# A change to a kernel

A Trainium2 kernel in Tile. Each change is traced through the code before it is run; then its result is given, and at the end why.

## The inputs

From the reference program:

~~~python
kernel_name = 'mk_cond_seq_d2_seqx_r2_c563f6'
~~~

The reference program's inputs, by name, type and shape:

~~~text
x: float32 [8, 512, 512]
cond_2048: float32 [8, 1024]
mask_BxSx1_fk1: float32 [8, 512, 1]
mask_BxS_ff1: float32 [8, 512]
L0_cond_ln_w: float32 [512]
L0_cond_ln_b: float32 [512]
L0_cond_Wq: float32 [512, 512]
L0_cond_bq: float32 [512]
L0_cond_Wk: float32 [512, 512]
L0_cond_bk: float32 [512]
L0_cond_Wv: float32 [512, 512]
L0_cond_bv: float32 [512]
L0_cond_W_emb: float32 [1024, 1024]
L0_cond_b_emb: float32 [1024]
L0_cond_ln2_w: float32 [512]
L0_cond_ln2_b: float32 [512]
L0_cond_W_out: float32 [512, 512]
L0_cond_b_out: float32 [512]
L1_cond_norm_w: float32 [512]
L1_cond_norm_b: float32 [512]
L1_cond_q_w: float32 [512, 512]
L1_cond_q_b: float32 [512]
L1_cond_k_w: float32 [512, 512]
L1_cond_k_b: float32 [512]
L1_cond_v_w: float32 [512, 512]
L1_cond_v_b: float32 [512]
L1_cond_emb_w: float32 [1024, 1024]
L1_cond_emb_b: float32 [1024]
L1_cond_sb_norm_w: float32 [512]
L1_cond_sb_norm_b: float32 [512]
L1_cond_out_w: float32 [512, 512]
L1_cond_out_b: float32 [512]
~~~

## The kernel

This version passes the check below.

~~~python
from contextlib import ExitStack
from itertools import chain, islice
import concourse.bass as bass
import concourse.tile as tile
from concourse import mybir
from concourse.masks import make_identity
from concourse._compat import with_exitstack
F32 = mybir.dt.float32
F32R = mybir.dt.float32r
AF = mybir.ActivationFunctionType
ALU = mybir.AluOpType
AX = mybir.AxisListType
B, S, D, TE = 8, 512, 512, 1024
P = 128
NC = S // P
ND = D // P
EPS = 1e-5
MASK = 1.0e6
MM = 216
TR = 107
COL = {}
_n = 0
VECS = (("ln_w", 4), ("ln_b", 4), ("ln2_w", 4), ("ln2_b", 4), ("b_emb", 8))
for _l in ("L0", "L1"):
    for _k, _w in VECS + (("mask", 32),):
        COL[_l, _k] = _n
        _n += _w
@with_exitstack
def kernel_body(ctx: ExitStack, tc: tile.TileContext, x, cond, mask0, mask1, w0, w1, out):
    nc = tc.nc
    layers = {"L0": w0, "L1": w1}
    masks = {"L0": mask0, "L1": mask1}
    const = ctx.enter_context(tc.tile_pool(name="const", bufs=1))
    wp = ctx.enter_context(tc.tile_pool(name="wp", bufs=1))
    sb = ctx.enter_context(tc.tile_pool(name="sb", bufs=2))
    sm = ctx.enter_context(tc.tile_pool(name="sm", bufs=2))
    ps = ctx.enter_context(tc.tile_pool(name="ps", bufs=2, space=bass.MemoryType.PSUM))
    dr = ctx.enter_context(tc.tile_pool(name="dr", bufs=1, space=bass.MemoryType.DRAM))
    BUFS = {"xc": 4, "xT": 16, "v": 6, "A": 11, "hl": 2, "yT": 4, "y": 3, "aux": 1, "stk": 4, "z": 1}
    BANKS = {"mm": 2, "S": 2, "ST": 2, "a": 1, "d": 1}
    def big(tag, name, dtype=F32, shape=(P, 512)):
        return sb.tile(list(shape), dtype, name=name, tag=tag, bufs=BUFS[tag])
    def bank(tag, name, parts=P):
        return ps.tile([parts, 512], F32, name=name, tag=tag, bufs=BANKS[tag])
    def mm_bank(name):
        return bank("mm", name)
    def chunk(i):
        return slice(i * P, (i + 1) * P)
    full = slice(0, 512)
    ident = const.tile([P, P], F32, name="ident")
    make_identity(nc, ident)
    mhalf = const.tile([P, NC], F32, name="mhalf")
    nc.gpsimd.memset(mhalf, -0.5)
    cols = const.tile([P, 112], F32, name="cols")
    def prep_cols(l, queue):
        rows = big("y", f"rows{l}", shape=(56, P))
        base = COL[l, "ln_w"]
        for k, n in VECS:
            r = COL[l, k] - base
            queue.dma_start(rows[r : r + n, :], layers[l][k].rearrange("(r c) -> r c", c=P))
        queue.dma_start(rows[24:56, :], masks[l].rearrange("b (c p) -> (b c) p", p=P))
        cps = mm_bank(f"cps{l}")
        nc.tensor.transpose(cps[:, :56], rows, ident[:56, :56])
        nc.vector.tensor_copy(cols[:, base : base + 56], cps[:, :56])
    def col(l, k, i):
        c = COL[l, k] + i
        return cols[:, c : c + 1]
    sel = const.tile([P, 2, P], F32R, name="sel")
    nc.gpsimd.memset(sel.bitcast(F32), 0.0)
    nc.gpsimd.memset(sel[0:2, 0].bitcast(F32), 1.0)
    nc.gpsimd.memset(sel[64:66, 1].bitcast(F32), 1.0)
    selq, selv = sel[:, 0, :], sel[:, 1, :]
    sel8 = const.tile([P, 8], F32, name="sel8")
    nc.vector.tensor_reduce(
        sel8, ident.rearrange("p (c b) -> p b c", c=4)[:, 0:8, :], AX.X, ALU.add
    )
    eg = const.tile([P, 4, 32], F32, name="eg")
    nc.gpsimd.memset(eg, 0.0)
    for g in range(4):
        nc.gpsimd.memset(eg[:, g, g : g + 1], 1.0)
    mbd = {}
    def prep_mask(l):
        mrow = big("hl", f"mrow{l}", shape=(B, 512))
        (nc.scalar if l == "L0" else nc.sync).dma_start(mrow, masks[l])
        nc.gpsimd.tensor_scalar(mrow, mrow, -1.0, MASK, ALU.add, ALU.mult)
        mhl = big("hl", f"mhl{l}", F32R, (B, 2, 512))
        nc.gpsimd.tensor_scalar(mhl[:, 0, :], mrow, 1.0, 0.0, ALU.mult, ALU.add)
        nc.gpsimd.tensor_tensor(mhl[:, 1, :], mrow, mhl[:, 0, :].bitcast(F32), ALU.subtract)
        mbd[l] = dr.tile([B, 2, 512], F32, name=f"mbd{l}")
        nc.gpsimd.dma_start(mbd[l], mhl.bitcast(F32))
    W = {"L0": {}, "L1": {}}
    def load_w(l, k):
        raw = big("stk", f"raw{l}{k}", shape=(P, ND, 512))
        for j in range(ND):
            nc.sync.dma_start(raw[:, j, :], layers[l][k][chunk(j), :])
        W[l]["raw" + k] = raw
    def split_w(l, k):
        raw = W[l]["raw" + k]
        W[l][k] = ([], [])
        for j in range(ND):
            hi = wp.tile([P, 512], F32R, name=f"{l}{k}h{j}", tag=f"{k}h{j}")
            lo = wp.tile([P, 512], F32R, name=f"{l}{k}l{j}", tag=f"{k}l{j}")
            if k == "Wo":
                nc.scalar.copy(hi, raw[:, j, :])
                nc.vector.tensor_tensor(lo, raw[:, j, :], hi.bitcast(F32), ALU.subtract)
            else:
                sc = col(l, "ln_w", j)
                nc.scalar.activation(hi, raw[:, j, :], AF.Copy, scale=sc)
                nc.vector.scalar_tensor_tensor(
                    lo, raw[:, j, :], sc, hi.bitcast(F32), ALU.mult, ALU.subtract
                )
            W[l][k][0].append(hi)
            W[l][k][1].append(lo)
    ROW = {"Wq": 0, "Wk": 32, "Wv": 64}
    def bias_begin(l, queue):
        w = layers[l]
        lnb32 = big("y", f"lnb32{l}", shape=(P, ND, 32))
        nc.gpsimd.memset(lnb32, 0.0)
        c = COL[l, "ln_b"]
        nc.vector.tensor_copy(lnb32[:, :, 0], cols[:, c : c + ND])
        bf = big("y", f"bf{l}", shape=(96, 512))
        nc.gpsimd.memset(bf, 0.0)
        for k, r in ROW.items():
            queue.dma_start(bf[r : r + 1, :], w["b" + k[1]].unsqueeze(0))
        W[l]["lnb32"], W[l]["bf"], W[l]["bps"] = lnb32, bf, bank("a", f"bps{l}", 96)
    def bias_fold(l, k):
        r = slice(ROW[k], ROW[k] + 32)
        bps, bf = W[l]["bps"], W[l]["bf"]
        for j in range(ND):
            nc.tensor.matmul(
                bps[r, :], W[l]["lnb32"][:, j, :], W[l]["raw" + k][:, j, :], start=(j == 0), stop=(j == ND - 1)
            )
        nc.vector.tensor_tensor(bf[r], bps[r], bf[r], ALU.add)
    def bias_rows_begin(l):
        bhl = const.tile([P, 512], F32R, name=f"bhl{l}", tag="bhl")
        nc.gpsimd.memset(bhl.bitcast(F32), 0.0)
        nc.gpsimd.memset(bhl[96:98].bitcast(F32), 1.0)
        W[l]["bhl"] = bhl
        W[l]["blo"] = big("y", f"blo{l}", F32R, (96, 512))
    def bias_rows(l, k):
        r = slice(ROW[k], ROW[k] + 32)
        bf, bhl, blo = W[l]["bf"], W[l]["bhl"], W[l]["blo"]
        nc.vector.tensor_copy(bhl[r], bf[r])
        nc.vector.tensor_tensor(blo[r], bf[r], bhl[r].bitcast(F32), ALU.subtract)
        nc.gpsimd.dma_start(
            bhl[ROW[k] + 1 : ROW[k] + 2].bitcast(F32), blo[ROW[k] : ROW[k] + 1].bitcast(F32)
        )
    def bias_cols(l):
        bt = bank("S", "bt")
        bf = W[l]["bf"]
        for g in range(4):
            nc.tensor.transpose(bt[:, 96 * g : 96 * g + 96], bf[:, chunk(g)], ident[:96, :96])
        bc = const.tile([P, 4, 2], F32, name="bcol")
        nc.vector.tensor_copy(
            bc, bt[:, 0:384].rearrange("p (g c e) -> p g c e", g=4, c=3)[:, :, 0:2, 0]
        )
        W[l]["bcol"] = bc
    def load_bo(l):
        bo = const.tile([P, 512], F32, name=f"bo{l}", tag="bo")
        nc.sync.dma_start(bo, layers[l]["bo"].partition_broadcast(P))
        W[l]["bo"] = bo
    silT = const.tile([P, 8, 32], F32, name="silT")
    def prep_cond():
        cs = big("hl", "cs", shape=(B, TE))
        nc.scalar.dma_start(cs, cond)
        nc.scalar.activation(cs, cs, AF.Silu)
        cp = mm_bank("cp")
        for kb in range(8):
            nc.tensor.transpose(cp[:, 8 * kb : 8 * kb + 8], cs[:, chunk(kb)], ident[:8, :8])
        nc.gpsimd.memset(silT, 0.0)
        nc.vector.tensor_copy(silT[:, :, 0:8], cp[:, 0:64].rearrange("p (k b) -> p k b", k=8))
    def prep_emb(l):
        ssb = []
        for h in range(2):
            ep = mm_bank(f"ep{l}{h}")
            for t in range(2):
                raw = big("stk", f"we{l}{h}{t}", shape=(P, 4, 512))
                nc.sync.dma_start(
                    raw,
                    layers[l]["W_emb"][512 * t : 512 * t + 512, 512 * h : 512 * h + 512].rearrange(
                        "(k p) e -> p k e", p=P
                    ),
                )
                for cg in range(4):
                    nc.tensor.matmul(
                        ep[32 * cg : 32 * cg + 32, :], silT[:, 4 * t + cg, :], raw[:, cg, :],
                        start=(t == 0), stop=(t == 1),
                    )
            ev = big("y", f"ev{l}{h}")
            nc.vector.tensor_copy(ev, ep)
            sp = mm_bank(f"sp{l}{h}")
            for j in range(ND):
                nc.tensor.matmul(sp[:, 8 * j : 8 * j + 8], ev[:, chunk(j)], sel8, start=True, stop=True)
            t = const.tile([P, ND, 8], F32, name=f"emb{l}{h}")
            for j in range(ND):
                nc.vector.tensor_scalar(
                    t[:, j, :], sp[:, 8 * j : 8 * j + 8], col(l, "b_emb", 4 * h + j), None, ALU.add
                )
            ssb.append(t)
        sc = const.tile([P, ND, 8], F32, name=f"sc{l}")
        sh = const.tile([P, ND, 8], F32, name=f"sh{l}")
        nc.vector.tensor_scalar(ssb[0], ssb[0], 1.0, None, ALU.add)
        for j in range(ND):
            nc.vector.tensor_scalar(sc[:, j, :], ssb[0][:, j, :], col(l, "ln2_w", j), None, ALU.mult)
            nc.vector.scalar_tensor_tensor(
                sh[:, j, :], ssb[0][:, j, :], col(l, "ln2_b", j), ssb[1][:, j, :], ALU.mult, ALU.add
            )
        for t in (sc, sh):
            nc.vector.tensor_scalar(t, t, 0.5, None, ALU.mult)
        W[l]["sc"], W[l]["sh"] = sc, sh
    def normalize(srcs, tag, dve=False):
        s = tag[0]
        mv = sm.tile([P, NC, 2], F32, name=f"mv{tag}", tag="mv" + s)
        for c in range(NC):
            st = sm.tile([P, 6], F32, name=f"st{tag}{c}", tag="st" + s)
            nc.vector.bn_stats(st, srcs[c])
            nc.vector.bn_aggr(mv[:, c, :], st)
        ve = sm.tile([P, NC], F32, name=f"ve{tag}", tag="ve" + s)
        nc.gpsimd.tensor_scalar(ve, mv[:, :, 1], 1.0, EPS, ALU.mult, ALU.add)
        rstd = sm.tile([P, NC], F32, name=f"rs{tag}", tag="rs" + s)
        nc.gpsimd.tensor_tensor(rstd, ve, mhalf, ALU.pow)
        if not dve:
            nm = sm.tile([P, NC], F32, name=f"nm{tag}", tag="nm" + s)
            nc.gpsimd.tensor_scalar(nm, mv[:, :, 0], -1.0, 0.0, ALU.mult, ALU.add)
        for c in range(NC):
            if dve:
                nc.vector.tensor_scalar(
                    srcs[c], srcs[c], mv[:, c, 0:1], rstd[:, c : c + 1], ALU.subtract, ALU.mult
                )
                continue
            nc.gpsimd.tensor_scalar(
                srcs[c], srcs[c], nm[:, c : c + 1], rstd[:, c : c + 1], ALU.add, ALU.mult
            )
    st = {}
    def load_x(l, b, src, dve=False):
        xs = []
        for c in range(NC):
            xt = big("xc", f"x{l}{b}{c}")
            nc.sync.dma_start(xt, src[chunk(c), :])
            xs.append(xt)
        normalize(xs, f"f{l}{b}", dve)
        st[l, "xs", b] = xs
    def run(gen):
        for _ in gen:
            pass
    def mix(a, b, na, nb):
        a, b = iter(a), iter(b)
        live = [True, True]
        while any(live):
            for i, (g, n) in enumerate(((a, na), (b, nb))):
                for _ in range(n):
                    c = next(g, None)
                    if c is None:
                        live[i] = False
                        break
                    yield c
    def transpose_x(l, b, tag="mm"):
        xs = st.pop((l, "xs", b))
        hi, lo = [], []
        for j in range(ND):
            tp = bank(tag, f"xp{l}{b}{j}")
            for c in range(NC):
                nc.tensor.transpose(tp[:, chunk(c)], xs[c][:, chunk(j)], ident)
                yield TR
            h = big("xT", f"xh{l}{b}{j}", F32R)
            o = big("xT", f"xl{l}{b}{j}", F32R)
            nc.scalar.copy(h, tp)
            nc.vector.tensor_tensor(o, tp, h.bitcast(F32), ALU.subtract)
            hi.append(h)
            lo.append(o)
        st[l, "xT", b] = (hi, lo)
    def project(pt, left, right, lsl, rsl, extra=None):
        n = 3 * ND + (extra is not None)
        i = 0
        for a, r in ((0, 0), (0, 1), (1, 0)):
            for j in range(ND):
                nc.tensor.matmul(
                    pt, left[a][j][:, lsl], right[r][j][:, rsl], start=(i == 0), stop=(i == n - 1)
                )
                i += 1
                yield MM
        if extra is not None:
            nc.tensor.matmul(pt, extra[0], extra[1], start=False, stop=True)
            yield MM
    def values(l, b):
        vs = []
        for c in range(NC):
            vp = mm_bank(f"vp{l}{b}{c}")
            yield from project(vp, st[l, "xT", b], W[l]["Wv"], chunk(c), full, (selv, W[l]["bhl"]))
            t = big("v", f"v{l}{b}{c}")
            nc.scalar.activation(t, vp, AF.Copy, scale=col(l, "mask", 4 * b + c))
            vs.append(t)
        st[l, "v", b] = vs
    def hidden(l, b, tag="mm"):
        ys = st.pop((l, "ys", b))
        sc, sh = W[l]["sc"], W[l]["sh"]
        hh, hl = [], []
        for j in range(ND):
            tp = bank(tag, f"hp{l}{b}{j}")
            for c in range(NC):
                nc.tensor.transpose(tp[:, chunk(c)], ys[c][:, chunk(j)], ident)
                yield TR
            h = big("xT", f"hh{l}{b}{j}", F32R)
            o = big("xT", f"hl{l}{b}{j}", F32R)
            f = big("y", f"sl{l}{b}{j}")
            z = big("z", f"z{l}{b}{j}")
            scj, shj = sc[:, j, b : b + 1], sh[:, j, b : b + 1]
            nc.scalar.activation(f, tp, AF.Tanh, bias=shj, scale=scj)
            nc.vector.tensor_scalar(z, tp, scj, shj, ALU.mult, ALU.add)
            nc.vector.scalar_tensor_tensor(f, f, 1.0, z, ALU.add, ALU.mult)
            nc.vector.tensor_copy(h, f)
            nc.vector.tensor_tensor(o, f, h.bitcast(F32), ALU.subtract)
            hh.append(h)
            hl.append(o)
        st[l, "h", b] = (hh, hl)
    def output(l, b, res, dst):
        h = st.pop((l, "h", b))
        for c in range(NC):
            xr = big("y", f"xr{l}{b}{c}")
            nc.sync.dma_start(xr, res[chunk(c), :])
            nc.gpsimd.tensor_tensor(xr, xr, W[l]["bo"], ALU.add)
            op = mm_bank(f"op{l}{b}{c}")
            yield from project(op, h, W[l]["Wo"], chunk(c), full)
            nc.vector.tensor_tensor(xr, xr, op, ALU.add)
            nc.sync.dma_start(dst[chunk(c), :], xr)
    x1 = [dr.tile([S, D], F32, name=f"x1_{b}") for b in range(B)]
    def l0_k(b):
        kr = big("hl", f"kr{b}", F32R)
        nc.gpsimd.memset(kr.bitcast(F32), 0.0)
        nc.gpsimd.memset(kr[32:34].bitcast(F32), 1.0)
        nc.gpsimd.dma_start(kr[96:98].bitcast(F32), mbd["L0"][b])
        ks = sm.tile([P, 4], F32, name=f"ks{b}", tag="ks")
        ke = []
        for i in range(4):
            kp = mm_bank(f"kp{b}{i}")
            yield from project(kp, W["L0"]["Wk"], st["L0", "xT", b], chunk(i), full, (W["L0"]["bhl"][:, chunk(i)], kr))
            nm = sm.tile([P, 1], F32, name=f"km{b}{i}", tag="km")
            nc.vector.tensor_reduce(nm, kp, AX.X, ALU.max, negate=True)
            t = big("A", f"ke{b}{i}")
            nc.scalar.activation(t, kp, AF.Exp, bias=nm, accum_out=ks[:, i : i + 1])
            ke.append(t)
        rk = sm.tile([P, 4], F32, name=f"rk{b}", tag="rk")
        nc.vector.reciprocal(rk, ks)
        st["ke", b], st["rk", b] = ke, rk
    def l0_kn(b):
        ke = st.pop(("ke", b))
        kn = []
        for c in range(NC):
            tp = bank("S", f"kt{b}{c}")
            for i in range(4):
                nc.tensor.transpose(tp[:, chunk(i)], ke[i][:, chunk(c)], ident)
                yield TR
            t = big("A", f"kn{b}{c}")
            nc.scalar.copy(t, tp)
            kn.append(t)
        st["kn", b] = kn
    def l0_att(b):
        kn, vs, rk = st.pop(("kn", b)), st.pop(("L0", "v", b)), st.pop(("rk", b))
        at = bank("a", f"at{b}")
        for i in range(4):
            for c in range(NC):
                for u in range(2):
                    h = slice(P * i + 64 * u, P * i + 64 * u + 64)
                    nc.tensor.matmul(
                        at[64 * u : 64 * u + 64, 64 * i : 64 * i + 64],
                        kn[c][:, h],
                        vs[c][:, h],
                        start=(c == 0),
                        stop=(c == NC - 1),
                    )
        ab = big("hl", f"ab{b}", shape=(P, 4, 130))
        nc.gpsimd.memset(ab, 0.0)
        nc.gpsimd.memset(ab[0:64, :, 128:129], 1.0)
        nc.gpsimd.memset(ab[64:128, :, 129:130], 1.0)
        at4 = at[:, 0:256].rearrange("p (i e) -> p i e", i=4)
        for u in range(2):
            r = slice(64 * u, 64 * u + 64)
            nc.vector.tensor_tensor(
                ab[r, :, r], at4[r], rk[r].unsqueeze(2).broadcast_to([64, 4, 64]), ALU.mult
            )
        st["ab", b] = ab
    def l0_q(b):
        qe = []
        for c in range(NC):
            qp = mm_bank(f"qp{b}{c}")
            yield from project(qp, st["L0", "xT", b], W["L0"]["Wq"], chunk(c), full, (selq, W["L0"]["bhl"]))
            q3 = qp.rearrange("p (h d) -> p h d", h=8)
            qm = sm.tile([P, 8], F32, name=f"qm{b}{c}", tag="qm")
            nc.vector.tensor_reduce(qm, q3, AX.X, ALU.max)
            t = big("A", f"qe{b}{c}")
            nc.vector.tensor_tensor(
                t.rearrange("p (h d) -> p h d", h=8), q3, qm.unsqueeze(2).broadcast_to([P, 8, 64]), ALU.subtract
            )
            nc.scalar.activation(t, t, AF.Exp)
            qe.append(t)
        st["qe", b] = qe
    def l0_y(b):
        qe, ab = st.pop(("qe", b)), st.pop(("ab", b))
        qt = []
        for i in range(4):
            tp = bank("S", f"qt{b}{i}")
            for c in range(NC):
                nc.tensor.transpose(tp[:, chunk(c)], qe[c][:, chunk(i)], ident)
                yield TR
            t = big("yT", f"qT{b}{i}")
            nc.scalar.copy(t, tp)
            qt.append(t)
        ys = []
        for c in range(NC):
            y = big("xT", f"yL0{b}{c}")
            for hf in range(2):
                yp = bank("ST", f"yp{b}{c}{hf}")
                for u in range(2):
                    i = 2 * hf + u
                    nc.tensor.matmul(
                        yp[:, 130 * u : 130 * u + 130], qt[i][:, chunk(c)], ab[:, i, :], start=True, stop=True
                    )
                    yield MM
                y3 = yp[:, 0:260].rearrange("p (u e) -> p u e", u=2)
                rd = sm.tile([P, 2, 2], F32, name=f"rd{b}{c}{hf}", tag="rd")
                nc.vector.reciprocal(rd, y3[:, :, 128:130])
                nc.vector.tensor_tensor(
                    y[:, 256 * hf : 256 * hf + 256].rearrange("p (u h d) -> p u h d", u=2, h=2),
                    y3[:, :, 0:128].rearrange("p u (h d) -> p u h d", h=2),
                    rd.unsqueeze(3).broadcast_to([P, 2, 2, 64]),
                    ALU.mult,
                )
            ys.append(y)
        normalize(ys, f"bL0{b}")
        st["L0", "ys", b] = ys
    qst, kst = [], []
    kc = const.tile([8, 4], F32, name="kc")
    nc.vector.tensor_reduce(kc, ident[0:8, 0:8].rearrange("p (j t) -> p j t", t=2), AX.X, ALU.add)
    def l1_init(i):
        q = big("stk", f"qst{i}", F32R, (106, 4, 512))
        k = big("stk", f"kst{i}", F32R, (106, 4, 512))
        nc.gpsimd.memset(q[96:98].bitcast(F32), 1.0)
        for j in range(4):
            t = big("y", f"kc{i}{j}", F32R, (8, 512))
            nc.vector.tensor_copy(t, kc[:, j : j + 1].broadcast_to([8, 512]))
            nc.sync.dma_start(k[98:106, j, :].bitcast(F32), t.bitcast(F32))
        qst.append(q)
        kst.append(k)
    def l1_qk(G):
        b, g = divmod(G, 4)
        for k, bi in (("Wk", 1), ("Wq", 0)):
            pp = mm_bank(f"pp{k}{G}")
            yield from project(pp, W["L1"][k], st["L1", "xT", b], chunk(g), full)
            hl = big("hl", f"hl{k}{G}", F32R, (P, 2, 512))
            bias = W["L1"]["bcol"][:, g, bi : bi + 1]
            nc.scalar.activation(hl[:, 0, :], pp, AF.Identity, bias=bias)
            nc.vector.scalar_tensor_tensor(
                hl[:, 1, :], pp, bias, hl[:, 0, :].bitcast(F32), ALU.add, ALU.subtract
            )
            n = 98 if k == "Wk" else 96
            d = dr.tile([n, 4, 512], F32, name=f"d{k}{G}", tag=f"d{k}", bufs=8)
            order = (0, 1, 0) if k == "Wq" else (0, 0, 1)
            for i, o in enumerate(order):
                nc.sync.dma_start(
                    d[32 * i : 32 * i + 32].rearrange("p j n -> j p n"), hl[:, o, :].bitcast(F32)
                )
            if k == "Wk":
                nc.sync.dma_start(d[96:98], mbd["L1"][b].unsqueeze(1).broadcast_to([2, 4, 512]))
            st["d", k, G] = d
    def l1_stack(G):
        nc.sync.dma_start(kst[G % 2][0:98].bitcast(F32), st.pop(("d", "Wk", G)))
        nc.sync.dma_start(qst[G % 2][0:96].bitcast(F32), st.pop(("d", "Wq", G)))
    def l1_max(G):
        q, k = qst[G % 2], kst[G % 2]
        nm = sm.tile([P, NC, 4], F32, name=f"nm{G}", tag="nm4")
        for c in range(NC):
            for j in range(4):
                sp = bank("S", f"s{G}{c}{j}")
                nc.tensor.matmul(sp, q[0:98, j, chunk(c)], k[0:98, j, :], start=True, stop=True)
                nc.vector.tensor_reduce(nm[:, c, j : j + 1], sp, AX.X, ALU.max, negate=True)
                yield
        mi = sm.tile([P, NC, 4, 2], F32R, name=f"mi{G}", tag="mi")
        nc.vector.tensor_copy(mi[:, :, :, 0], nm)
        nc.vector.tensor_tensor(mi[:, :, :, 1], nm, mi[:, :, :, 0].bitcast(F32), ALU.subtract)
        mp = bank("S", f"mp{G}", 32)
        nc.tensor.transpose(mp[:, :P], mi.bitcast(F32).rearrange("p c j t -> p (c j t)"), ident)
        aux = big("aux", f"aux{G}", F32R, (32, P))
        nc.scalar.copy(aux, mp[:, :P])
        for c in range(NC):
            nc.sync.dma_start(
                q[98:106, :, chunk(c)].bitcast(F32),
                aux[8 * c : 8 * c + 8].bitcast(F32).unsqueeze(1).broadcast_to([8, 4, P]),
            )
    def l1_att(G):
        b, g = divmod(G, 4)
        q, k = qst[G % 2], kst[G % 2]
        if g == 0:
            st["den", b] = bank("d", f"den{b}")
            st["yT", b] = []
        st["yp", G] = bank("a", f"yT{G}")
        st["acc", G] = []
        for m in range(NC):
            cur = []
            for j in range(4):
                sp = bank("ST", f"t{G}{m}{j}")
                nc.tensor.matmul(sp, k[:, j, chunk(m)], q[:, j, :], start=True, stop=True)
                e = big("A", f"e{G}{m}{j}")
                nc.scalar.activation(e, sp, AF.Exp)
                cur.append(e)
                if j == 1 and m > 0:
                    l1_av(G, m - 1)
                yield
            st["e", G, m] = cur
    def l1_av(G, m):
        b, g = divmod(G, 4)
        es, yp = st.pop(("e", G, m)), st["yp", G]
        for j in range(4):
            h = 4 * g + j
            nc.tensor.matmul(
                yp[32 * j : 32 * j + 32, :],
                st["L1", "v", b][m][:, 32 * h : 32 * h + 32],
                es[j],
                start=(m == 0),
                stop=(m == NC - 1),
            )
        acc = st["acc", G]
        if m == 0:
            acc.extend(es)
        else:
            for j in range(4):
                eng = nc.vector if m == NC - 1 or (m == NC - 2 and j < 2) else nc.gpsimd
                eng.tensor_tensor(acc[j], acc[j], es[j], ALU.add)
        if m == NC - 1:
            t = big("yT", f"yTs{G}")
            nc.vector.tensor_copy(t, st.pop(("yp", G)))
            st["yT", b].append(t)
    def l1_den(G):
        b, g = divmod(G, 4)
        den = st["den", b]
        acc = st.pop(("acc", G))
        for j in range(4):
            nc.tensor.matmul(
                den[32 * j : 32 * j + 32, :], eg[:, g, :], acc[j], start=(g == 0), stop=(g == 3)
            )
    def l1_y(b):
        dn = big("y", f"dn{b}")
        nc.scalar.copy(dn, st.pop(("den", b)))
        dp = mm_bank(f"dp{b}")
        for c in range(NC):
            nc.tensor.transpose(dp[:, chunk(c)], dn[:, chunk(c)], ident)
            yield TR
        rd = sm.tile([P, NC, 4, 4], F32, name=f"rdd{b}", tag="rdd")
        d4 = dp.rearrange("p (c j r) -> p c j r", c=4, j=4)
        for c in range(NC):
            nc.vector.reciprocal(rd[:, c].rearrange("p g j -> p j g"), d4[:, c, :, 0:4])
        yT = st.pop(("yT", b))
        ys = []
        for c in range(NC):
            tp = mm_bank(f"yt{b}{c}")
            for g in range(4):
                nc.tensor.transpose(tp[:, chunk(g)], yT[g][:, chunk(c)], ident)
                yield TR
            y = big("xT", f"yL1{b}{c}")
            nc.vector.tensor_tensor(
                y.rearrange("p (h d) -> p h d", h=16),
                tp.rearrange("p (h d) -> p h d", h=16),
                rd[:, c].rearrange("p g j -> p (g j)").unsqueeze(2).broadcast_to([P, 16, 32]),
                ALU.mult,
            )
            ys.append(y)
        normalize(ys, f"bL1{b}")
        st["L1", "ys", b] = ys
    prep_cols("L0", nc.scalar)
    bias_begin("L0", nc.scalar)
    bias_rows_begin("L0")
    load_x("L0", 0, x[0], dve=True)
    for k in ("Wk", "Wv", "Wq"):
        load_w("L0", k)
    prep_mask("L0")
    split_w("L0", "Wk")
    bias_fold("L0", "Wk")
    bias_rows("L0", "Wk")
    run(transpose_x("L0", 0, "S"))
    for k in ("Wv", "Wq"):
        bias_fold("L0", k)
        bias_rows("L0", k)
    load_x("L0", 1, x[1])
    load_w("L0", "Wo")
    split_w("L0", "Wv")
    split_w("L0", "Wq")
    prep_cond()
    for b in range(B + 1):
        last = b == B
        if last:
            first, second = chain(l1_qk(0), l1_qk(1)), chain(l1_qk(2), l1_qk(3))
        else:
            first, second = l0_k(b), values("L0", b)
        if b == 0:
            run(first)
            run(second)
            run(l0_kn(b))
            split_w("L0", "Wo")
            load_bo("L0")
        else:
            run(mix(l0_y(b - 1), first, 4, 6))
            if last:
                l1_init(0)
                l1_stack(0)
            run(islice(second, 26 if not last else 24))
            run(mix(hidden("L0", b - 1, "S"), second, 4, 7))
            tail = output("L0", b - 1, x[b - 1], x1[b - 1])
            if not last:
                run(mix(l0_kn(b), tail, 4, 12))
            else:
                load_x("L1", 1, x1[1])
                tail = mix(values("L1", 0), tail, 13, 12)
                run(mix(l1_max(0), tail, 1, 6))
        if last:
            break
        if b == B - 1:
            load_x("L1", 0, x1[0])
        elif b > 0:
            load_x("L0", b + 1, x[b + 1])
        l0_att(b)
        if b == 0:
            prep_emb("L0")
        if b == B - 2:
            for k in ("Wk", "Wv", "Wq", "Wo"):
                load_w("L1", k)
        if b == B - 1:
            bias_begin("L1", nc.sync)
            split_w("L1", "Wk")
            bias_fold("L1", "Wk")
            split_w("L1", "Wv")
            bias_fold("L1", "Wv")
            bias_fold("L1", "Wq")
            bias_cols("L1")
        nxt = transpose_x("L1", 0, "S") if b == B - 1 else transpose_x("L0", b + 1, "S")
        run(mix(nxt, l0_q(b), 4, 13))
        if b == B - 1:
            split_w("L1", "Wq")
            bias_rows_begin("L1")
            bias_rows("L1", "Wv")
        if b == 1:
            prep_cols("L1", nc.sync)
            prep_mask("L1")
            prep_emb("L1")
    split_w("L1", "Wo")
    load_bo("L1")
    l1_init(1)
    l1_stack(1)
    def filler(b):
        n = b + 1
        if n == B:
            l1_den(4 * b - 1)
            yield from l1_y(b - 1)
            yield from hidden("L1", b - 1)
            yield from output("L1", b - 1, x1[b - 1], out[b - 1])
            return
        if b == 0:
            yield from transpose_x("L1", n)
        yield from l1_qk(4 * n)
        if b > 0:
            l1_den(4 * b - 1)
            yield from mix(l1_y(b - 1), l1_qk(4 * n + 1), 4, 5)
            yield from l1_qk(4 * n + 2)
            yield from mix(hidden("L1", b - 1), l1_qk(4 * n + 3), 4, 6)
            yield from output("L1", b - 1, x1[b - 1], out[b - 1])
        else:
            for g in range(1, 4):
                yield from l1_qk(4 * n + g)
        if n + 1 < B:
            yield from mix(transpose_x("L1", n + 1), values("L1", n), 4, 13)
        else:
            yield from values("L1", n)
    NG = 4 * B
    LEAD = 3
    for b in range(B):
        n = b + 1
        if n + 1 < B:
            load_x("L1", n + 1, x1[n + 1])
        fill = filler(b)
        pre = 0.3 if n < B else 0.0
        total = (1.0 * (b > 0) * (20 * TR + 16 * TR + 48 * MM) + (n < B) * (16 * TR + 148 * MM)) / 4
        for g in range(4):
            G = 4 * b + g
            state = [0.0]
            def pump(cost):
                state[0] += cost
                while state[0] > 0:
                    c = next(fill, None)
                    if c is None:
                        break
                    state[0] -= c
            if G > 0:
                l1_av(G - 1, NC - 1)
            pump(pre * total)
            mx = l1_max(G + 1) if G + 1 < NG else iter(())
            for i, _ in enumerate(l1_att(G)):
                if i >= LEAD:
                    next(mx, None)
                    if i % 4 == 3:
                        next(mx, None)
                if i == 5 and g > 0:
                    l1_den(G - 1)
                pump((1 - pre) * total / 16)
            run(mx)
            if G + 2 < NG:
                l1_stack(G + 2)
        run(fill)
    l1_av(NG - 1, NC - 1)
    l1_den(NG - 1)
    run(l1_y(B - 1))
    run(hidden("L1", B - 1))
    run(output("L1", B - 1, x1[B - 1], out[B - 1]))
_L0 = (("ln_w", "ln_w"), ("ln_b", "ln_b"), ("Wq", "Wq"), ("bq", "bq"), ("Wk", "Wk"), ("bk", "bk"),
       ("Wv", "Wv"), ("bv", "bv"), ("W_emb", "W_emb"), ("b_emb", "b_emb"), ("ln2_w", "ln2_w"),
       ("ln2_b", "ln2_b"), ("Wo", "W_out"), ("bo", "b_out"))
_L1 = (("ln_w", "norm_w"), ("ln_b", "norm_b"), ("Wq", "q_w"), ("bq", "q_b"), ("Wk", "k_w"), ("bk", "k_b"),
       ("Wv", "v_w"), ("bv", "v_b"), ("W_emb", "emb_w"), ("b_emb", "emb_b"), ("ln2_w", "sb_norm_w"),
       ("ln2_b", "sb_norm_b"), ("Wo", "out_w"), ("bo", "out_b"))
def kernel(**inputs):
    import numpy as _np
    import concourse.bacc as _bacc
    import concourse.tile as _tile
    from concourse import mybir as _mybir
    from concourse.bass_utils import run_bass_kernel_spmd as _run
    nc = _bacc.Bacc("TRN2", target_bir_lowering=False, num_devices=1)
    arrays = {}
    def arg(name, shape=None):
        a = _np.ascontiguousarray(inputs[name])
        if shape is not None:
            a = a.reshape(shape)
        arrays[f"in_{name}"] = a
        return nc.dram_tensor(f"in_{name}", a.shape, _mybir.dt.from_np(a.dtype), kind="ExternalInput").ap()
    x = arg("x")
    cond = arg("cond_2048")
    m0 = arg("mask_BxSx1_fk1", (B, S))
    m1 = arg("mask_BxS_ff1")
    w0 = {k: arg("L0_cond_" + n) for k, n in _L0}
    w1 = {k: arg("L1_cond_" + n) for k, n in _L1}
    out = nc.dram_tensor("out_0", (B, S, D), F32, kind="ExternalOutput").ap()
    with _tile.TileContext(nc) as tc:
        kernel_body(tc, x, cond, m0, m1, w0, w1, out)
    r = _run(nc, [arrays], core_ids=[0])
    return r.results[0]["out_0"]
~~~

## The check

Each version is built for the chip and then run in the instruction-level simulator with its race detector on. The run must end, and the outputs must be finite and agree with the reference within bounds. A version can fail by a data race, a semaphore race, a deadlock, NaN or inf, wrong values, a read of memory that it has not written, or a refusal by the build. The simulator fills memory that was never written with NaN and refuses most reads of bytes that still belong to an earlier tile. Tile gives a tile its slot at its first write; tiles of one tag take their slots in the order in which the code first writes them, while other ready work may be reordered; a deadlock over slots is found when the kernel is built. The race detector takes semaphore waits and drains, with what follows from them, as order. Queue order serves between TensorE's matmuls and transposes, except in the row-tile case below; on another engine it does not order a compute instruction's write after an earlier compute instruction's read, whatever the distance. It also counts as data races, when nothing orders them, two engines on one PSUM bank and 32-partition quadrant, reads included; two matmuls from different row tiles of one tiling mode into one bank and quadrant; and two Pool instructions in which different Q7 cores both read or both write the same 16 partitions, the cores being counted from each operand's start partition. A wait on an engine's compute instruction covers its earlier compute instructions. Most reads of SBUF or PSUM bytes last written under another tensor's name are refused, padding included.

## Change 1, to the kernel above

~~~diff
--- before.py
+++ after.py
@@ -18,11 +18,11 @@
 MASK = 1.0e6
 MM = 216
 TR = 107
+COLS = {"ln_w": 4, "ln_b": 4, "ln2_w": 4, "ln2_b": 4, "b_emb": 8, "mask": 32}
 COL = {}
 _n = 0
-VECS = (("ln_w", 4), ("ln_b", 4), ("ln2_w", 4), ("ln2_b", 4), ("b_emb", 8))
 for _l in ("L0", "L1"):
-    for _k, _w in VECS + (("mask", 32),):
+    for _k, _w in COLS.items():
         COL[_l, _k] = _n
         _n += _w
 @with_exitstack
@@ -36,7 +36,7 @@
     sm = ctx.enter_context(tc.tile_pool(name="sm", bufs=2))
     ps = ctx.enter_context(tc.tile_pool(name="ps", bufs=2, space=bass.MemoryType.PSUM))
     dr = ctx.enter_context(tc.tile_pool(name="dr", bufs=1, space=bass.MemoryType.DRAM))
-    BUFS = {"xc": 4, "xT": 16, "v": 6, "A": 11, "hl": 2, "yT": 4, "y": 3, "aux": 1, "stk": 4, "z": 1}
+    BUFS = {"xc": 4, "xT": 8, "v": 6, "A": 11, "hl": 2, "yT": 4, "y": 3, "aux": 1, "stk": 6, "z": 1}
     BANKS = {"mm": 2, "S": 2, "ST": 2, "a": 1, "d": 1}
     def big(tag, name, dtype=F32, shape=(P, 512)):
         return sb.tile(list(shape), dtype, name=name, tag=tag, bufs=BUFS[tag])
@@ -52,16 +52,22 @@
     mhalf = const.tile([P, NC], F32, name="mhalf")
     nc.gpsimd.memset(mhalf, -0.5)
     cols = const.tile([P, 112], F32, name="cols")
-    def prep_cols(l, queue):
-        rows = big("y", f"rows{l}", shape=(56, P))
-        base = COL[l, "ln_w"]
-        for k, n in VECS:
+    def load_cols(l, keys, queue):
+        n = sum(COLS[k] for k in keys)
+        base = COL[l, keys[0]]
+        rows = big("A", f"rows{l}{base}", shape=(n, P))
+        for k in keys:
             r = COL[l, k] - base
-            queue.dma_start(rows[r : r + n, :], layers[l][k].rearrange("(r c) -> r c", c=P))
-        queue.dma_start(rows[24:56, :], masks[l].rearrange("b (c p) -> (b c) p", p=P))
-        cps = mm_bank(f"cps{l}")
-        nc.tensor.transpose(cps[:, :56], rows, ident[:56, :56])
-        nc.vector.tensor_copy(cols[:, base : base + 56], cps[:, :56])
+            if k == "mask":
+                src = masks[l].rearrange("b (c p) -> (b c) p", p=P)
+            else:
+                src = layers[l][k].rearrange("(r c) -> r c", c=P)
+            queue.dma_start(rows[r : r + COLS[k], :], src)
+        return rows, base, n
+    def prep_cols(rows, base, n):
+        cps = mm_bank(f"cps{base}")
+        nc.tensor.transpose(cps[:, :n], rows, ident[:n, :n])
+        nc.vector.tensor_copy(cols[:, base : base + n], cps[:, :n])
     def col(l, k, i):
         c = COL[l, k] + i
         return cols[:, c : c + 1]
@@ -79,15 +85,19 @@
     for g in range(4):
         nc.gpsimd.memset(eg[:, g, g : g + 1], 1.0)
     mbd = {}
-    def prep_mask(l):
-        mrow = big("hl", f"mrow{l}", shape=(B, 512))
-        (nc.scalar if l == "L0" else nc.sync).dma_start(mrow, masks[l])
+    def load_mask():
+        mrow = big("v", "mrow", shape=(2 * B, 512))
+        for i, l in enumerate(masks):
+            nc.scalar.dma_start(mrow[B * i : B * i + B], masks[l])
+        return mrow
+    def prep_mask(mrow):
         nc.gpsimd.tensor_scalar(mrow, mrow, -1.0, MASK, ALU.add, ALU.mult)
-        mhl = big("hl", f"mhl{l}", F32R, (B, 2, 512))
+        mhl = big("hl", "mhl", F32R, (2 * B, 2, 512))
         nc.gpsimd.tensor_scalar(mhl[:, 0, :], mrow, 1.0, 0.0, ALU.mult, ALU.add)
         nc.gpsimd.tensor_tensor(mhl[:, 1, :], mrow, mhl[:, 0, :].bitcast(F32), ALU.subtract)
-        mbd[l] = dr.tile([B, 2, 512], F32, name=f"mbd{l}")
-        nc.gpsimd.dma_start(mbd[l], mhl.bitcast(F32))
+        d = dr.tile([2 * B, 2, 512], F32, name="mbd")
+        nc.gpsimd.dma_start(d, mhl.bitcast(F32))
+        mbd["L0"], mbd["L1"] = d[0:B], d[B : 2 * B]
     W = {"L0": {}, "L1": {}}
     def load_w(l, k):
         raw = big("stk", f"raw{l}{k}", shape=(P, ND, 512))
@@ -112,17 +122,19 @@
             W[l][k][0].append(hi)
             W[l][k][1].append(lo)
     ROW = {"Wq": 0, "Wk": 32, "Wv": 64}
-    def bias_begin(l, queue):
-        w = layers[l]
+    def bias_begin(l):
         lnb32 = big("y", f"lnb32{l}", shape=(P, ND, 32))
         nc.gpsimd.memset(lnb32, 0.0)
-        c = COL[l, "ln_b"]
-        nc.vector.tensor_copy(lnb32[:, :, 0], cols[:, c : c + ND])
         bf = big("y", f"bf{l}", shape=(96, 512))
         nc.gpsimd.memset(bf, 0.0)
-        for k, r in ROW.items():
-            queue.dma_start(bf[r : r + 1, :], w["b" + k[1]].unsqueeze(0))
         W[l]["lnb32"], W[l]["bf"], W[l]["bps"] = lnb32, bf, bank("a", f"bps{l}", 96)
+    def bias_load(l, keys, queue):
+        for k in keys:
+            r = ROW[k]
+            queue.dma_start(W[l]["bf"][r : r + 1, :], layers[l]["b" + k[1]].unsqueeze(0))
+    def bias_cast(l):
+        c = COL[l, "ln_b"]
+        nc.vector.tensor_copy(W[l]["lnb32"][:, :, 0], cols[:, c : c + ND])
     def bias_fold(l, k):
         r = slice(ROW[k], ROW[k] + 32)
         bps, bf = W[l]["bps"], W[l]["bf"]
@@ -162,17 +174,19 @@
     silT = const.tile([P, 8, 32], F32, name="silT")
     def prep_cond():
         cs = big("hl", "cs", shape=(B, TE))
-        nc.scalar.dma_start(cs, cond)
-        nc.scalar.activation(cs, cs, AF.Silu)
+        th = big("hl", "th", shape=(B, TE))
+        nc.sync.dma_start(cs, cond)
+        nc.gpsimd.tensor_scalar(cs, cs, 0.5, 0.0, ALU.mult, ALU.add)
+        nc.scalar.activation(th, cs, AF.Tanh)
+        nc.vector.scalar_tensor_tensor(cs, th, 1.0, cs, ALU.add, ALU.mult)
         cp = mm_bank("cp")
         for kb in range(8):
             nc.tensor.transpose(cp[:, 8 * kb : 8 * kb + 8], cs[:, chunk(kb)], ident[:8, :8])
         nc.gpsimd.memset(silT, 0.0)
         nc.vector.tensor_copy(silT[:, :, 0:8], cp[:, 0:64].rearrange("p (k b) -> p k b", k=8))
-    def prep_emb(l):
-        ssb = []
+    def load_emb(l):
+        W[l]["we"] = []
         for h in range(2):
-            ep = mm_bank(f"ep{l}{h}")
             for t in range(2):
                 raw = big("stk", f"we{l}{h}{t}", shape=(P, 4, 512))
                 nc.sync.dma_start(
@@ -181,16 +195,25 @@
                         "(k p) e -> p k e", p=P
                     ),
                 )
+                W[l]["we"].append(raw)
+    def prep_emb(l):
+        ssb = []
+        for h in range(2):
+            ep = mm_bank(f"ep{l}{h}")
+            for t in range(2):
+                raw = W[l]["we"][2 * h + t]
                 for cg in range(4):
                     nc.tensor.matmul(
                         ep[32 * cg : 32 * cg + 32, :], silT[:, 4 * t + cg, :], raw[:, cg, :],
                         start=(t == 0), stop=(t == 1),
                     )
+                yield 4 * MM
             ev = big("y", f"ev{l}{h}")
             nc.vector.tensor_copy(ev, ep)
             sp = mm_bank(f"sp{l}{h}")
             for j in range(ND):
                 nc.tensor.matmul(sp[:, 8 * j : 8 * j + 8], ev[:, chunk(j)], sel8, start=True, stop=True)
+                yield 2 * MM
             t = const.tile([P, ND, 8], F32, name=f"emb{l}{h}")
             for j in range(ND):
                 nc.vector.tensor_scalar(
@@ -254,16 +277,21 @@
                         live[i] = False
                         break
                     yield c
+    def pair(l, b, name):
+        if l == "L1" or (name == "x" and b % 2 == 0):
+            return lambda j: [big("xT", f"{name}{p}{l}{b}{j}", F32R) for p in "hl"]
+        blocks = [big("stk", f"{name}{p}{l}{b}", F32R, (P, ND, 512)) for p in "hl"]
+        return lambda j: [t[:, j, :] for t in blocks]
     def transpose_x(l, b, tag="mm"):
         xs = st.pop((l, "xs", b))
         hi, lo = [], []
+        alloc = pair(l, b, "x")
         for j in range(ND):
             tp = bank(tag, f"xp{l}{b}{j}")
             for c in range(NC):
                 nc.tensor.transpose(tp[:, chunk(c)], xs[c][:, chunk(j)], ident)
                 yield TR
-            h = big("xT", f"xh{l}{b}{j}", F32R)
-            o = big("xT", f"xl{l}{b}{j}", F32R)
+            h, o = alloc(j)
             nc.scalar.copy(h, tp)
             nc.vector.tensor_tensor(o, tp, h.bitcast(F32), ALU.subtract)
             hi.append(h)
@@ -295,19 +323,19 @@
         ys = st.pop((l, "ys", b))
         sc, sh = W[l]["sc"], W[l]["sh"]
         hh, hl = [], []
+        alloc = pair(l, b, "h")
         for j in range(ND):
             tp = bank(tag, f"hp{l}{b}{j}")
             for c in range(NC):
                 nc.tensor.transpose(tp[:, chunk(c)], ys[c][:, chunk(j)], ident)
                 yield TR
-            h = big("xT", f"hh{l}{b}{j}", F32R)
-            o = big("xT", f"hl{l}{b}{j}", F32R)
+            h, o = alloc(j)
             f = big("y", f"sl{l}{b}{j}")
             z = big("z", f"z{l}{b}{j}")
             scj, shj = sc[:, j, b : b + 1], sh[:, j, b : b + 1]
             nc.scalar.activation(f, tp, AF.Tanh, bias=shj, scale=scj)
-            nc.vector.tensor_scalar(z, tp, scj, shj, ALU.mult, ALU.add)
-            nc.vector.scalar_tensor_tensor(f, f, 1.0, z, ALU.add, ALU.mult)
+            nc.scalar.activation(z, tp, AF.Identity, bias=shj, scale=scj)
+            nc.gpsimd.scalar_tensor_tensor(f, f, 1.0, z, ALU.add, ALU.mult)
             nc.vector.tensor_copy(h, f)
             nc.vector.tensor_tensor(o, f, h.bitcast(F32), ALU.subtract)
             hh.append(h)
@@ -407,7 +435,7 @@
             qt.append(t)
         ys = []
         for c in range(NC):
-            y = big("xT", f"yL0{b}{c}")
+            y = big("xc", f"yL0{b}{c}")
             for hf in range(2):
                 yp = bank("ST", f"yp{b}{c}{hf}")
                 for u in range(2):
@@ -463,32 +491,33 @@
                 nc.sync.dma_start(d[96:98], mbd["L1"][b].unsqueeze(1).broadcast_to([2, 4, 512]))
             st["d", k, G] = d
     def l1_stack(G):
-        nc.sync.dma_start(kst[G % 2][0:98].bitcast(F32), st.pop(("d", "Wk", G)))
-        nc.sync.dma_start(qst[G % 2][0:96].bitcast(F32), st.pop(("d", "Wq", G)))
+        nc.sync.dma_start(kst[G % 3][0:98].bitcast(F32), st.pop(("d", "Wk", G)))
+        nc.sync.dma_start(qst[G % 3][0:96].bitcast(F32), st.pop(("d", "Wq", G)))
     def l1_max(G):
-        q, k = qst[G % 2], kst[G % 2]
+        q, k = qst[G % 3], kst[G % 3]
         nm = sm.tile([P, NC, 4], F32, name=f"nm{G}", tag="nm4")
         for c in range(NC):
             for j in range(4):
+                if c or j:
+                    yield
                 sp = bank("S", f"s{G}{c}{j}")
                 nc.tensor.matmul(sp, q[0:98, j, chunk(c)], k[0:98, j, :], start=True, stop=True)
                 nc.vector.tensor_reduce(nm[:, c, j : j + 1], sp, AX.X, ALU.max, negate=True)
-                yield
         mi = sm.tile([P, NC, 4, 2], F32R, name=f"mi{G}", tag="mi")
         nc.vector.tensor_copy(mi[:, :, :, 0], nm)
         nc.vector.tensor_tensor(mi[:, :, :, 1], nm, mi[:, :, :, 0].bitcast(F32), ALU.subtract)
-        mp = bank("S", f"mp{G}", 32)
-        nc.tensor.transpose(mp[:, :P], mi.bitcast(F32).rearrange("p c j t -> p (c j t)"), ident)
-        aux = big("aux", f"aux{G}", F32R, (32, P))
-        nc.scalar.copy(aux, mp[:, :P])
-        for c in range(NC):
-            nc.sync.dma_start(
-                q[98:106, :, chunk(c)].bitcast(F32),
-                aux[8 * c : 8 * c + 8].bitcast(F32).unsqueeze(1).broadcast_to([8, 4, P]),
-            )
+        mp = bank("S", f"mp{G}", 8)
+        for c in range(NC):
+            nc.tensor.transpose(mp[:, chunk(c)], mi[:, c].bitcast(F32).rearrange("p j t -> p (j t)"), ident)
+        aux = big("aux", f"aux{G}", F32R, (8, 512))
+        nc.scalar.copy(aux, mp)
+        nc.sync.dma_start(
+            q[98:106].bitcast(F32), aux.bitcast(F32).unsqueeze(1).broadcast_to([8, 4, 512])
+        )
+        yield
     def l1_att(G):
         b, g = divmod(G, 4)
-        q, k = qst[G % 2], kst[G % 2]
+        q, k = qst[G % 3], kst[G % 3]
         if g == 0:
             st["den", b] = bank("d", f"den{b}")
             st["yT", b] = []
@@ -527,7 +556,7 @@
                 eng.tensor_tensor(acc[j], acc[j], es[j], ALU.add)
         if m == NC - 1:
             t = big("yT", f"yTs{G}")
-            nc.vector.tensor_copy(t, st.pop(("yp", G)))
+            nc.scalar.copy(t, st.pop(("yp", G)))
             st["yT", b].append(t)
     def l1_den(G):
         b, g = divmod(G, 4)
@@ -555,7 +584,7 @@
             for g in range(4):
                 nc.tensor.transpose(tp[:, chunk(g)], yT[g][:, chunk(c)], ident)
                 yield TR
-            y = big("xT", f"yL1{b}{c}")
+            y = big("xc", f"yL1{b}{c}")
             nc.vector.tensor_tensor(
                 y.rearrange("p (h d) -> p h d", h=16),
                 tp.rearrange("p (h d) -> p h d", h=16),
@@ -565,25 +594,24 @@
             ys.append(y)
         normalize(ys, f"bL1{b}")
         st["L1", "ys", b] = ys
-    prep_cols("L0", nc.scalar)
-    bias_begin("L0", nc.scalar)
+    bias_begin("L0")
     bias_rows_begin("L0")
+    prep_cols(*load_cols("L0", ("ln_w", "ln_b"), nc.scalar))
+    bias_load("L0", ("Wk",), nc.scalar)
+    mrow = load_mask()
     load_x("L0", 0, x[0], dve=True)
+    prep_mask(mrow)
+    bias_cast("L0")
     for k in ("Wk", "Wv", "Wq"):
         load_w("L0", k)
-    prep_mask("L0")
+    bias_load("L0", ("Wv", "Wq"), nc.sync)
     split_w("L0", "Wk")
     bias_fold("L0", "Wk")
     bias_rows("L0", "Wk")
     run(transpose_x("L0", 0, "S"))
-    for k in ("Wv", "Wq"):
-        bias_fold("L0", k)
-        bias_rows("L0", k)
+    prep_cols(*load_cols("L0", list(COLS)[2:], nc.sync))
+    load_w("L0", "Wo")
     load_x("L0", 1, x[1])
-    load_w("L0", "Wo")
-    split_w("L0", "Wv")
-    split_w("L0", "Wq")
-    prep_cond()
     for b in range(B + 1):
         last = b == B
         if last:
@@ -591,7 +619,16 @@
         else:
             first, second = l0_k(b), values("L0", b)
         if b == 0:
+            bias_fold("L0", "Wv")
+            bias_rows("L0", "Wv")
             run(first)
+            split_w("L0", "Wv")
+            bias_fold("L0", "Wq")
+            bias_rows("L0", "Wq")
+            split_w("L0", "Wq")
+            prep_cond()
+            load_emb("L0")
+            l1_cols = load_cols("L1", list(COLS), nc.sync)
             run(second)
             run(l0_kn(b))
             split_w("L0", "Wo")
@@ -618,12 +655,18 @@
             load_x("L0", b + 1, x[b + 1])
         l0_att(b)
         if b == 0:
-            prep_emb("L0")
+            run(prep_emb("L0"))
+        if b == 2:
+            run(prep_emb("L1"))
         if b == B - 2:
-            for k in ("Wk", "Wv", "Wq", "Wo"):
+            for k in ("Wk", "Wv"):
                 load_w("L1", k)
         if b == B - 1:
-            bias_begin("L1", nc.sync)
+            for k in ("Wq", "Wo"):
+                load_w("L1", k)
+            bias_begin("L1")
+            bias_load("L1", ROW, nc.sync)
+            bias_cast("L1")
             split_w("L1", "Wk")
             bias_fold("L1", "Wk")
             split_w("L1", "Wv")
@@ -637,71 +680,61 @@
             bias_rows_begin("L1")
             bias_rows("L1", "Wv")
         if b == 1:
-            prep_cols("L1", nc.sync)
-            prep_mask("L1")
-            prep_emb("L1")
+            prep_cols(*l1_cols)
+            load_emb("L1")
     split_w("L1", "Wo")
     load_bo("L1")
-    l1_init(1)
-    l1_stack(1)
+    for i in (1, 2):
+        l1_init(i)
+        l1_stack(i)
+    NG = 4 * B
+    LEAD = 6
+    SLOW = 2.5
+    def slow(gen):
+        for c in gen:
+            yield SLOW * c
     def filler(b):
         n = b + 1
-        if n == B:
-            l1_den(4 * b - 1)
-            yield from l1_y(b - 1)
-            yield from hidden("L1", b - 1)
-            yield from output("L1", b - 1, x1[b - 1], out[b - 1])
-            return
-        if b == 0:
-            yield from transpose_x("L1", n)
-        yield from l1_qk(4 * n)
         if b > 0:
             l1_den(4 * b - 1)
-            yield from mix(l1_y(b - 1), l1_qk(4 * n + 1), 4, 5)
-            yield from l1_qk(4 * n + 2)
-            yield from mix(hidden("L1", b - 1), l1_qk(4 * n + 3), 4, 6)
+            yield from slow(l1_y(b - 1))
+            yield from slow(hidden("L1", b - 1))
+            if n < B:
+                load_x("L1", n, x1[n])
             yield from output("L1", b - 1, x1[b - 1], out[b - 1])
-        else:
-            for g in range(1, 4):
+        if n < B:
+            yield from slow(transpose_x("L1", n))
+            for g in range(4):
                 yield from l1_qk(4 * n + g)
-        if n + 1 < B:
-            yield from mix(transpose_x("L1", n + 1), values("L1", n), 4, 13)
-        else:
             yield from values("L1", n)
-    NG = 4 * B
-    LEAD = 3
+    maxes = chain.from_iterable(l1_max(G) for G in range(1, NG))
+    for _ in range(LEAD):
+        next(maxes)
     for b in range(B):
         n = b + 1
-        if n + 1 < B:
-            load_x("L1", n + 1, x1[n + 1])
         fill = filler(b)
-        pre = 0.3 if n < B else 0.0
-        total = (1.0 * (b > 0) * (20 * TR + 16 * TR + 48 * MM) + (n < B) * (16 * TR + 148 * MM)) / 4
+        total = (b > 0) * (36 * SLOW * TR + 48 * MM) + (n < B) * (16 * SLOW * TR + 148 * MM)
+        state = [0.0]
+        def pump(cost):
+            state[0] += cost
+            while state[0] > 0:
+                c = next(fill, None)
+                if c is None:
+                    break
+                state[0] -= c
         for g in range(4):
             G = 4 * b + g
-            state = [0.0]
-            def pump(cost):
-                state[0] += cost
-                while state[0] > 0:
-                    c = next(fill, None)
-                    if c is None:
-                        break
-                    state[0] -= c
             if G > 0:
                 l1_av(G - 1, NC - 1)
-            pump(pre * total)
-            mx = l1_max(G + 1) if G + 1 < NG else iter(())
             for i, _ in enumerate(l1_att(G)):
-                if i >= LEAD:
-                    next(mx, None)
-                    if i % 4 == 3:
-                        next(mx, None)
+                next(maxes, None)
+                if i == 4 and 0 < G < NG - 2:
+                    while ("d", "Wq", G + 2) not in st:
+                        state[0] -= next(fill)
+                    l1_stack(G + 2)
                 if i == 5 and g > 0:
                     l1_den(G - 1)
-                pump((1 - pre) * total / 16)
-            run(mx)
-            if G + 2 < NG:
-                l1_stack(G + 2)
+                pump(total / 64)
         run(fill)
     l1_av(NG - 1, NC - 1)
     l1_den(NG - 1)
~~~

### Trace

1. Hunks in order.
- `COLS` replaces `VECS`; `COL` is filled from it.
- `BUFS`: `xT` 16 to 8, `stk` 4 to 6.
- `load_cols`/`prep_cols`: `rows` moves from tag `y` to `A` and is loaded in parts.
- `load_mask`/`prep_mask`: one 16-row `mrow` (tag `v`), one `mhl`, one DRAM tile `mbd`.
- `bias_begin` is split into begin, load and cast.
- `prep_cond` computes SiLU through Tanh; `load_emb` is split from `prep_emb`, now a generator.
- `pair`: L0 hidden and odd-b L0 x go to two `stk` tiles; the rest stay in `xT`.
- `hidden`: z on ScalarE, the product on GpSimd.
- `y` tiles move from `xT` to `xc`.
- `kst`/`qst` become three pairs; `l1_max` yields differently; `mp`/`aux` become [8, 512].
- yT copy on ScalarE; prologue, filler and main loop reordered.

2. SBUF space, per partition.
- `sb`: xc 8192, xT 16384, v 12288, A 22528, hl 8192, yT 8192, y 6144, aux 2048, stk 49152, z 2048, total 135168.
- `wp`: 32 tiles of 2048, 65536.
- `const`: ident 512, mhalf 32, cols 448, sel 1024, sel8 32, eg 512, bhl 2048, bo 2048, bcol 32, silT 1024, emb 512, sc/sh 512, kc 32, total 8768.
- `sm`: about 1472 with padding to 32.
- The sum is 210944. The Trainium skill's SBUF page gives about 208 KiB usable, 212992. It fits with 2048 bytes left. The growth is only `aux`, since xT and stk cancel.

3. Column layout. Offsets are ln_w 0, ln_b 4, ln2_w 8, ln2_b 12, b_emb 16, mask 24, and L1 starts at 56. The first load has n=8, base 0. `list(COLS)[2:]` gives 4+4+8+32=48, base 8. L1 gives 56, base 56. Are columns read early? `split_w("L0","Wk")` and `bias_cast` need 0..7, written first. `values("L0",0)` needs the mask, written before the loop. `prep_emb("L1")` at b=2 needs L1's b_emb, written at the end of b=1. All are written first.

4. Tag `A` (11). `l1_cols` is held from b=0 to the end of b=1. At b=1 the live tiles are: rows 1 + qe0 4 + ke1 4 = 9; then rows 1 + ke1 4 + kn1 4 = 9; then rows 1 + kn1 4 + qe1 4 = 9. A strict ring would make ke1's third tile wait on the late transpose, but slots come from a pool of free ones, so 9 of 11 suffices.

5. Masks. `mrow[0:8]` and `[8:16]` are both DMA-written before the Pool ops on 16 rows starting at partition 0. `mbd["L1"]` is `d[B : 2 * B]`, so `[b]` gives [2, 512] as before. `hl` (2 slots) sees mhl, kr0, cs, th, ab0; mhl ends with its DMA and kr0 with l0_k(0), both before cs and th are written.

6. Bias. `bf` is memset, then rows are DMA'd, and each fold follows its row's load. Does l0_k(0) read `bhl` before Wq's rows exist? It reads all 128 partitions, but `bias_rows_begin` memset them to 0, and `kr` is 0 on rows 0..31. Finite and correct. The `y` tag holds lnb32, bf and blo, exactly 3; the next `y` tile, `ev`, comes after `bias_rows("L0","Wq")`.

7. SiLU: cs=0.5x, then (tanh(cs)+1)*cs equals x·sigmoid(x). Both DVE inputs start at partition 0.

8. Tag `stk` (6).
- b=0: four raws, then four `we`. Wk, Wv and Wq have been folded and split before `load_emb`, and Wo is split before `prep_emb`; `x1`'s pair follows `prep_emb("L0")`.
- End of b=1: x1 ended at `l0_q(1)` and hidden0 at its output, so four `we` fit. b=2: hidden1 makes 6 exactly; `prep_emb("L1")` frees four before x3.
- b=6: raw Wk, Wv and x7's pair make 4. b=7: hidden6 makes 6 and ends in output(6), which precedes loading Wq and Wo: 6 again.
- b=8: raw Wo 1 + qst0/kst0 2 + hidden7 2 = 5. After `split_w("L1","Wo")`, pairs 1 and 2 bring the permanent count to 6. `pair` sends every L1 tile to xT, so nothing asks again. No cycle.

9. Tag `xT` (8). x0, x2, x4, x6 of L0 each occupy 8 for one b and end at `l0_q(b)`; the next even one is written at the end of b+1. L1 x0 is written at the end of b=7, after x6 ended. In the filler the order is hidden(b-1), output, transpose_x(n), qk, values: each set of 8 ends before the next begins.

10. Tag `xc` (4). b=1: y0 needs x1, which was transposed at the end of b=0; x2 is loaded after hidden(0). b=8: y7, then hidden, then `load_x("L1", 1, x1[1])`. In filler(0), `transpose_x` frees it before `l1_y(0)` in filler(1); `load_x(n)` comes after `hidden`. Closed.

11. `hidden`: f and z are SBUF tiles, so the GpSimd ban on PSUM is respected; z is read from PSUM by ScalarE, which may read it. The single z slot is rewritten only after Pool's read, which Tile orders. Operands start at partition 0, so the Pool cores keep their own partitions. The skill does not say that GpSimd refuses this instruction; it remains a small doubt.

12. `l1_max` gives 15 yields between its 16 steps and one after the DMA: 16. Six leading `next` calls put max(G+1)'s end at att(G) i=9 and max(G+2)'s first step at i=10. `l1_stack(G + 2)` runs at i=4, before it, into buffer (G+2)%3 = (G-1)%3, whose att is finished. G=0 is excluded because stack(2) was done earlier. G=29 stacks 31, the last. For g=2, 3 the `while` would pull qk(4n), qk(4n+1) from the current filler if they were still missing; for g=0, 1 with b > 0 the previous filler was run to its end, and for b=0, g=1 qk(3) was run before the loop. No StopIteration.

13. `mp`: each transpose of [128, 8] gives [8, 128] in chunk c, so all [8, 512] is written before the copy. Row 2j+t goes to q[98+2j+t], as with the four old DMAs.

14. `den` (one bank): the first pump, after i=0, runs `l1_den(4b-1)` and the `dn` copy before den b's first write at G=4b+1, i=5. `l1_av(4b-1,3)` precedes it, so `acc` is complete.

15. `v` (6): values(n) may wait for l1_av(4b+3, ·) with two `mm` banks held. Does that path need `mm`? Scores use `ST`, AV uses `a`, max uses `S`; none does, and qk of the next block precedes values. It drains. For `yT` at b=7, 16 pumps of about 312 come to about 5000 against 20 slowed transposes of 267, about 5350, so yTs28 may be coded slightly before the old yT ends; those transposes need only `mm` and `xc`, so no cycle.

16. Weighing. The riskiest new access is the rewriting of a `qst`/`kst` buffer at i=4. It is closed by the three pairs and by `maxes` reaching max(G+2) only at i=10. The exact fill of `stk` at 6 is closed by `load_w` of Wq and Wo moving to b=7 after output(6). Residual doubt is the GpSimd instruction and the 2048 spare bytes. The forecast is that the version passes.

Verdict before the run: it passes the check (chance of passing: 83 in 100).

### Result

The version was refused by the build.

~~~text
ValueError: I-981: Engine Pool is invalid for TensorScalarPtr instruction. Must be DVE. A scalar_tensor_tensor runs only on the Vector engine (DVE), and the compiler refuses the program. Use nc.vector.scalar_tensor_tensor
  line 642, in kernel_body: run(mix(hidden("L0", b - 1, "S"), second, 4, 7))
  line 267, in run: for _ in gen:
  line 275, in mix: c = next(g, None)
  line 338, in hidden: nc.gpsimd.scalar_tensor_tensor(f, f, 1.0, z, ALU.add, ALU.mult)
~~~

## Trying a fix

The message refuses the Pool engine for a TensorScalarPtr instruction and points at line 338, `nc.gpsimd.scalar_tensor_tensor(f, f, 1.0, z, ALU.add, ALU.mult)` in `hidden`, reached through `mix` for the first L0 hidden block. Step 11 of the trace weighed this instruction only as a small doubt. The change moved the product from `nc.vector` to `nc.gpsimd`, and the fused scalar-and-tensor form exists on the Vector engine alone. A repair has to compute (f + 1) * z without that form on Pool. Going back to `nc.vector` would also be accepted, but would undo the move. A Pool `tensor_scalar` that adds 1.0, followed by a Pool `tensor_tensor` that multiplies by z, keeps it; `prep_mask` already uses both forms on Pool. Every other printed `scalar_tensor_tensor` is on `nc.vector`.

~~~diff
--- before.py
+++ after.py
@@ -336,5 +336,6 @@
             nc.scalar.activation(f, tp, AF.Tanh, bias=shj, scale=scj)
             nc.scalar.activation(z, tp, AF.Identity, bias=shj, scale=scj)
-            nc.gpsimd.scalar_tensor_tensor(f, f, 1.0, z, ALU.add, ALU.mult)
+            nc.gpsimd.tensor_scalar(f, f, 1.0, 1.0, ALU.add, ALU.mult)
+            nc.gpsimd.tensor_tensor(f, f, z, ALU.mult)
             nc.vector.tensor_copy(h, f)
             nc.vector.tensor_tensor(o, f, h.bitcast(F32), ALU.subtract)
~~~

Both replacement instructions are of forms that the kernel already runs on Pool, and f and z lie in SBUF, with all operands starting at partition 0. Multiplying by 1.0 changes nothing, so the value stays (f + 1) * z. No tile, slot or byte is added, and Tile orders the in-place pair. What remains is a fault that the refusal hid: the 2048 spare bytes of SBUF, the exactly full `stk` tag, or the reordered main loop. A pass is expected. Chance of passing: 80 in 100.

The patched version passed the check.

The run confirms that the build accepts the two Pool instructions in place of the fused one and that the outputs stay within bounds; the patched version was not run on a chip. The patch cures the fault for the check and keeps the product on GpSimd, at the price of one more Pool instruction per block; `nc.vector` is another place for the product. The forecast's "2048 spare bytes" is wrong: with `sm` at 1856 bytes, about 1,500 remain.

## Why change 1 failed

The rule comes from the build's refusal: the fused `scalar_tensor_tensor` belongs to the Vector engine alone, even with an immediate scalar and both tensors in SBUF. Operand memory and timing play no part, and the refusal comes while the kernel body is traced, before scheduling and simulation. Before the change, the same call in `hidden` stood on `nc.vector`, and that protected it.

On a chip. The build refuses this version, so no program exists and nothing reaches a chip.

The trace in hindsight. Step 11 stood on the faulty line and let it pass. It checked memory, slot order and partitions of `f` and `z`, and of the instruction itself wrote only "it remains a small doubt". Whether the engine has the operation was left unsettled, and step 16 carried that doubt into a pass at 83.

The printed code gave a strong hint, not a proof. Every other `scalar_tensor_tensor`, in `split_w`, `prep_emb`, `l1_qk` and the new `prep_cond`, is on `nc.vector`. The other printed Pool calls are `memset`, `tensor_scalar`, `tensor_tensor` and DMA starts. The move to Pool therefore introduced a pairing used nowhere in the passing kernel. The patched version computes the product with two of the forms already present on Pool.

The space sum of step 2 is short. Padded to 32 bytes and with two slots per tag, `sm` takes 1856 bytes, not 1472: 640 for the ten `normalize` tags, 320 for `ks`, `km`, `rk`, `qm` and `rd`, 128 for `nm4`, 256 for `mi` and 512 for `rdd`. The total is 211328, which leaves about 1,500 bytes of about 208 KiB instead of the 2048 that steps 2 and 16 state; it still fits. Step 12's count of sixteen yields holds. The run of the patched version showed no second fault.

To carry over. When a change moves a `scalar_tensor_tensor` to another engine, check first that the engine has the instruction: the build accepts it on `nc.vector` only, even with an immediate scalar and SBUF operands.
